# A change to a kernel

A Trainium2 kernel in Tile. Each change is traced through the code before it is run; then its result is given, and at the end why.

## The inputs

From the reference program:

~~~python
kernel_name = 'mk_xattn_seq_d4_seqx_r4_b829f0'
~~~

The reference program's inputs, by name, type and shape:

~~~text
x: float32 [8, 100, 512]
ctx_2048: float32 [8, 361, 512]
mask_Bx1xSxS2_ff0: float32 [8, 1, 100, 361]
L0_xattn_Wq: float32 [512, 512]
L0_xattn_bq: float32 [512]
L0_xattn_Wk: float32 [512, 128]
L0_xattn_bk: float32 [128]
L0_xattn_Wv: float32 [512, 128]
L0_xattn_bv: float32 [128]
L0_xattn_Wo: float32 [512, 512]
L0_xattn_bo: float32 [512]
L0_xattn_gamma: float32 [512]
L0_xattn_beta: float32 [512]
L1_xattn_ln1_w: float32 [512]
L1_xattn_ln1_b: float32 [512]
L1_xattn_ln2_w: float32 [512]
L1_xattn_ln2_b: float32 [512]
L1_xattn_maa_x: float32 [512]
L1_xattn_maa_w: float32 [512]
L1_xattn_maa_k: float32 [512]
L1_xattn_maa_v: float32 [512]
L1_xattn_maa_r: float32 [512]
L1_xattn_maa_g: float32 [512]
L1_xattn_maa_w1: float32 [512, 160]
L1_xattn_maa_w2: float32 [5, 32, 512]
L1_xattn_time_decay: float32 [512]
L1_xattn_decay_w1: float32 [512, 64]
L1_xattn_decay_w2: float32 [64, 512]
L1_xattn_faaaa: float32 [32, 16, 1]
L1_xattn_Wr: float32 [512, 512]
L1_xattn_Wk: float32 [512, 512]
L1_xattn_Wv: float32 [512, 512]
L1_xattn_Wg: float32 [512, 512]
L1_xattn_Wo: float32 [512, 512]
L1_xattn_gn_w: float32 [512]
L1_xattn_gn_b: float32 [512]
L1_xattn_fmaa_k: float32 [512]
L1_xattn_fmaa_r: float32 [512]
L1_xattn_fWk: float32 [512, 512]
L1_xattn_fWr: float32 [512, 512]
L1_xattn_fWv: float32 [512, 512]
L2_xattn_w_q: float32 [512, 512]
L2_xattn_w_k: float32 [512, 512]
L2_xattn_w_v: float32 [512, 512]
L2_xattn_w_o: float32 [512, 512]
L2_xattn_alpha: float32 []
L3_xattn_ln1_scale: float32 [512]
L3_xattn_ln1_offset: float32 [512]
L3_xattn_wq1: float32 [512, 2048]
L3_xattn_bq1: float32 [2048]
L3_xattn_wk1: float32 [512, 2048]
L3_xattn_bk1: float32 [2048]
L3_xattn_wv1: float32 [512, 2048]
L3_xattn_bv1: float32 [2048]
L3_xattn_wo1: float32 [2048, 512]
L3_xattn_bo1: float32 [512]
L3_xattn_bias_k1: float32 [1, 1, 16, 128]
L3_xattn_bias_v1: float32 [1, 1, 16, 128]
L3_xattn_ln2_scale: float32 [512]
L3_xattn_ln2_offset: float32 [512]
L3_xattn_wq2: float32 [512, 2048]
L3_xattn_bq2: float32 [2048]
L3_xattn_wk2: float32 [512, 2048]
L3_xattn_bk2: float32 [2048]
L3_xattn_wv2: float32 [512, 2048]
L3_xattn_bv2: float32 [2048]
L3_xattn_wo2: float32 [2048, 512]
L3_xattn_bo2: float32 [512]
L3_xattn_bias_k2: float32 [1, 1, 16, 128]
L3_xattn_bias_v2: float32 [1, 1, 16, 128]
L3_xattn_ln_mlp_scale: float32 [512]
L3_xattn_ln_mlp_offset: float32 [512]
L3_xattn_w_fc1: float32 [512, 2048]
L3_xattn_b_fc1: float32 [2048]
L3_xattn_w_fc2: float32 [2048, 512]
L3_xattn_b_fc2: float32 [512]
~~~

## The kernel

This version passes the check below. Parts that the changes do not touch are left out, as marked.

~~~python
from contextlib import ExitStack
import numpy as np
import concourse.bass as bass
import concourse.tile as tile
from concourse import mybir
from concourse._compat import with_exitstack
from concourse.masks import make_identity
F32 = mybir.dt.float32
AF = mybir.ActivationFunctionType
ALU = mybir.AluOpType
AX = mybir.AxisListType
PSUM = bass.MemoryType.PSUM
P = 128
B, L, C, S = 8, 100, 512, 361
T = B * L
NC = C // P
HB = B // 2
HT = HB * L
BLK = ((0, 128), (128, 128), (256, S - 256))
KB = 121
FLT_MAX = 3.4028234663852886e38
PV = [
# ... lines 23 to 33 left out
PV_AT, PV_N = {}, 0
# ... lines 35 to 37 left out
RV = [
# ... lines 39 to 41 left out
RV_AT, RV_N = {}, 0
# ... lines 43 to 46 left out
def kernel_body(ctx: ExitStack, tc: tile.TileContext, d: dict, out: bass.AP):
    nc = tc.nc
    const = ctx.enter_context(tc.tile_pool(name="const", bufs=1))
    xpool = ctx.enter_context(tc.tile_pool(name="xres", bufs=1))
    ident = const.tile([P, P], F32, tag="ident", name="ident")
    make_identity(nc, ident)
    pv = const.tile([P, PV_N], F32, tag="pv", name="pv")
    nc.sync.dma_start(out=pv, in_=d["pvec"])
    eps6 = const.tile([P, 1], F32, tag="eps6", name="eps6")
    nc.vector.memset(eps6, 1e-6)
    eps5 = const.tile([P, 1], F32, tag="eps5", name="eps5")
    nc.vector.memset(eps5, 1e-5)
    alpha = const.tile([P, 1], F32, tag="alpha", name="alpha")
    mv = const.tile([L, B, 2], F32, tag="mv", name="mv")
    rstd = const.tile([L, B], F32, tag="rstd", name="rstd")
    def col(name, c):
        at = PV_AT[name] + c
        return pv[:, at : at + 1]
    def row_bcast(dst, name, parts, lo=0, n=None):
        at, size = RV_AT[name]
        n = size if n is None else n
        nc.sync.dma_start(out=dst, in_=d["rvec"][0:1, at + lo : at + lo + n].to_broadcast([parts, n]))
    row_bcast(alpha, "L2_xattn_alpha", P)
    x = [xpool.tile([L, C], F32, tag=f"x{b}", name=f"x{b}") for b in range(B)]
    def load(pool, name, k, n, tag, lo=None):
        t = pool.tile([P, k, n], F32, tag=tag, name=tag)
        src = d[name] if lo is None else d[name][:, lo : lo + n]
        nc.sync.dma_start(out=t, in_=src.rearrange("(c p) n -> p c n", p=P))
        return t
    def mm_sum(dst, pairs):
        for i, (lt, r) in enumerate(pairs):
            nc.tensor.matmul(dst, lhsT=lt, rhs=r, start=(i == 0), stop=(i == len(pairs) - 1))
    def stats(pool, b, into=None):
        st = pool.tile([L, 6], F32, tag="bnst", name="bnst")
        nc.vector.bn_stats(st, x[b])
        nc.vector.bn_aggr((mv if into is None else into)[:, b, :], st)
    def finish_stats(eps):
        nc.scalar.activation(rstd, mv[:, :, 1], AF.Sqrt, bias=eps[:L], scale=1.0)
        nc.vector.reciprocal(rstd, rstd)
    def normalized(dst, b):
        nc.vector.tensor_scalar(
            dst, x[b], mv[:, b, 0:1], rstd[:, b : b + 1], ALU.subtract, ALU.mult
        )
    def layer_norm_half(dst, h, pool, psum, tag, scale, offset, bufs=2):
# ... lines 91 to 96 left out
        for i, b in enumerate(bs):
            t = pool.tile([L, C], F32, tag="xhat", name="xhat", bufs=bufs)
            normalized(t, b)
            pt = psum.tile([P, 512], F32, tag=tag, name="pt")
# ... lines 101 to 107 left out
    NH = 16
    prep = ctx.enter_context(tc.tile_pool(name="prep", bufs=1))
    def new_hT():
        return prep.tile([P, NC, HT], F32, tag="hT", name="hT")
    def prepare(layer, tmp, into):
        wx = prep.tile([P, NC, NH], F32, tag=f"wx{layer}", name="wx")
        hv = tmp.tile([NH, 3, P], F32, tag="hv", name="hv", bufs=1)
# ... lines 115 to 118 left out
        dkd = folded.tile([NH, P], F32, tag=f"dk{layer}", name="dkd")
        nc.sync.dma_start(out=dkd, in_=dk)
        nc.vector.tensor_tensor(hv[:, 1], dk, hv[:, 2], ALU.mult)
        ch = prep.tile([NH, 1], F32, tag=f"ch{layer}", name="ch")
        nc.vector.tensor_reduce(ch, hv[:, 1], AX.X, ALU.add)
        dv = prep.tile([P, NH], F32, tag=f"dv{layer}", name="dv")
        at, bt = PV_AT[f"L3_xattn_bias_v{layer}"], PV_AT[f"L3_xattn_bv{layer}"]
# ... lines 126 to 128 left out
        for h in range(NH + 2):
            if h < NH:
                wq = tmp.tile([P, NC, P], F32, tag="wqx", name="wqx", bufs=3)
                nc.sync.dma_start(out=wq, in_=d[f"L3_xattn_wq{layer}"][h])
                kb = tmp.tile([P, P], F32, tag="kb", name="kb", bufs=3)
# ... lines 134 to 146 left out
    folded = ctx.enter_context(tc.tile_pool(name="folded", bufs=1, space=bass.MemoryType.DRAM))
    carry = wctx.enter_context(tc.tile_pool(name="carry", bufs=1))
    mv1 = const.tile([L, B, 2], F32, tag="mv1", name="mv1")
    rstd1 = const.tile([L, B], F32, tag="rstd1", name="rstd1")
    groups = ((0, 1, 2, 3), (4, 5, 6), (7,))
    wpool = wctx.enter_context(tc.tile_pool(name="w", bufs=4))
    rows0, factors, UB = [], [], 2
    def fold_chunk(c, left, right, dst, pf, pool):
        mm_sum(pf, [(left[:, i, c * P : (c + 1) * P], right[:, i, :]) for i in range(NC)])
        t = pool.tile([P, C], F32, tag="rr", name="fo", bufs=1)
        nc.scalar.copy(t, pf)
        nc.sync.dma_start(out=dst[:, c, :], in_=t)
    wqk_d = folded.tile([P, NC, C], F32, tag="wqk", name="wqk_d")
    wvo_d = folded.tile([P, NC, C], F32, tag="wvo", name="wvo_d")
    with ExitStack() as es:
        p1 = es.enter_context(tc.tile_pool(name="l0_1", bufs=1))
        p2 = es.enter_context(tc.tile_pool(name="l0_2", bufs=2))
        p4 = es.enter_context(tc.tile_pool(name="l0_4", bufs=4))
        ps = es.enter_context(tc.tile_pool(name="l0_ps", bufs=2, space=PSUM))
        NPAIR, PROWS, QR = 4, 800, 115
        row_tiles = [(r, min(QR, PROWS - r)) for r in range(0, PROWS, QR)]
        HV = 17
        keys3 = (0, KB, S - KB)
        wk = load(p1, "L0_xattn_Wk", NC, P, "wk")
        qmask = p1.tile([P, 2], F32, tag="qmask", name="qmask")
        nc.sync.dma_start(out=qmask, in_=d["qmask"])
        kT = p1.tile([P, B, S], F32, tag="kT", name="kT")
        v = p1.tile([KB, B, 3, 8 * HV + 16], F32, tag="v", name="v")
        nc.gpsimd.memset(v, 1.0)
        qb = p1.tile([P, 4, 2], F32, tag="qb", name="qb")
# ... lines 177 to 179 left out
        wv = bv = wq = wo = xT = bo = gamma = beta = None
        turn0 = [0]
        def evict0(o, i):
            turn0[0] += 1
            if turn0[0] % 2:
                nc.scalar.copy(o, i)
            else:
                nc.vector.tensor_copy(o, i)
        def keys_values(b):
            cx = p2.tile([P, NC, S], F32, tag="cx", name="cx")
            nc.sync.dma_start(
                out=cx, in_=d["ctxT"][:, b * S : (b + 1) * S].rearrange("(c p) s -> p c s", p=P)
            )
            nonlocal wv, bv, wq, wo, xT, bo, gamma, beta
            if b == 0:
                wq = load(wpool, "L0_xattn_Wq", NC, C, "w")
                xT = p1.tile([P, NC, T], F32, tag="xT", name="xT")
                nc.sync.dma_start(out=xT, in_=d["xT"].rearrange("(c p) t -> p c t", p=P))
                wv = load(p1, "L0_xattn_Wv", NC, P, "wv")
                bv = p1.tile([P, P], F32, tag="bv", name="bv")
                row_bcast(bv, "L0_xattn_bv", P)
            if b == 1:
                for i in range(B):
                    nc.sync.dma_start(out=x[i], in_=d["x"][i])
                wo = load(wpool, "L0_xattn_Wo", NC, C, "w")
                bo = p1.tile([L, C], F32, tag="bo", name="bo")
                row_bcast(bo, "L0_xattn_bo", L)
                gamma = p1.tile([L, C], F32, tag="gamma", name="gamma")
                row_bcast(gamma, "L0_xattn_gamma", L)
                beta = p1.tile([L, C], F32, tag="beta", name="beta")
                row_bcast(beta, "L0_xattn_beta", L)
            if b == 2:
                factors.extend(load(wpool, f"L2_xattn_w_{j}", NC, C, "w") for j in "qk")
            pk = ps.tile([P, 512], F32, tag="av", name="pk")
            mm_sum(pk[:, :S], [(wk[:, c, :], cx[:, c, :]) for c in range(NC)])
            nc.scalar.activation(kT[:, b, :], pk[:, :S], AF.Identity, bias=col("L0_xattn_bk", 0), scale=1.0)
            yield
            pw = ps.tile([P, 512], F32, tag="av", name="pw")
            for k, lo in enumerate(keys3):
                mm_sum(pw[:KB, k * P : (k + 1) * P], [(cx[:, c, lo : lo + KB], wv[:, c, :]) for c in range(NC)])
            for k in range(3):
                nc.vector.tensor_tensor(
                    v[:, b, k, : 8 * HV].rearrange("p (h e) -> p h e", e=HV)[:, :, :16],
                    pw[:KB, k * P : (k + 1) * P].rearrange("p (h e) -> p h e", e=16),
                    bv[:KB].rearrange("p (h e) -> p h e", e=16),
                    ALU.add,
                )
            nc.gpsimd.memset(v[: 3 * KB - S, b, 2, :], 0.0)
        def queries(b, qz):
            for g in range(4):
                if g == 2:
                    yield
                pq = ps.tile([P, 512], F32, tag="av", name="pq")
                mm_sum(
                    pq[:, : 2 * L],
                    [(wq[:, c, g * P : (g + 1) * P], xT[:, c, b * L : (b + 2) * L]) for c in range(NC)],
                )
                src = pq[:, : 2 * L].rearrange("p (b l) -> p b l", l=L)
                nc.scalar.activation(
                    qz[:, :, 0, g, :], src, AF.Identity, bias=qb[:, g, 0:1], scale=qmask[:, 0:1]
                )
                nc.vector.tensor_scalar(
                    qz[:, :, 1, g, :], src, qmask[:, 1:2], qb[:, g, 1:2], ALU.mult, ALU.add
                )
        def masks(b):
            tiles = []
            for r0, n in row_tiles:
                mk = p2.tile([QR, S], F32, tag="mask", name="mask", bufs=6)
                tiles.append(mk)
                done, lo = 0, r0 % L
                while done < n:
                    m = min(n - done, L - lo)
                    nc.sync.dma_start(
                        out=mk[done : done + m], in_=d["mask_Bx1xSxS2_ff0"][b, 0, lo : lo + m]
                    )
                    done, lo = done + m, 0
            return tiles
        def scores(b, t, qz):
            r0, n = row_tiles[t]
            banks = []
            for p in range(NPAIR):
                ch = slice(32 * p, 32 * p + 32)
                sc = ps.tile([P, 512], F32, tag="sc", name="sc", bufs=4)
# ... lines 263 to 269 left out
        def softmaxed(t, sc, mk):
            n = row_tiles[t][1]
            pr = p4.tile([QR, S], F32, tag="pr", name="pr", bufs=6)
            nm = p4.tile([QR, 1], F32, tag="nm", name="nm", bufs=6)
            nc.vector.tensor_tensor_reduce(
                out=pr[:n], in0=sc[:n, :S], in1=mk[t][:n], scale=-1.0, scalar=FLT_MAX,
                op0=ALU.add, op1=ALU.min, accum_out=nm[:n],
            )
            nc.scalar.activation(pr[:n], pr[:n], AF.Exp, bias=nm[:n], scale=-1.0)
            return pr
        def turned(t, p, pr, at):
            r0, n = row_tiles[t]
            pt = ps.tile([P, 512], F32, tag="tp", name="pt")
            for k, lo in enumerate(keys3):
                nc.tensor.transpose(pt[:KB, k * n : (k + 1) * n], pr[:n, lo : lo + KB], ident[:n, :n])
            def copied():
                turn0[0] = p
                evict0(at[:, :, r0 : r0 + n], pt[:KB, : 3 * n].rearrange("p (k r) -> p k r", r=n))
            return copied
        def finish(bs):
            cols = slice(bs[0], bs[-1] + 1)
            nc.scalar.activation(rstd[:, cols], mv[:, cols, 1], AF.Sqrt, bias=eps6[:L], scale=1.0)
            nc.vector.reciprocal(rstd[:, cols], rstd[:, cols])
            for b in bs:
                yield
                nc.vector.scalar_tensor_tensor(x[b], x[b], mv[:, b, 0:1], gamma, ALU.subtract, ALU.mult)
                nc.vector.scalar_tensor_tensor(x[b], x[b], rstd[:, b : b + 1], beta, ALU.mult, ALU.add)
                stats(p2, b, mv1)
            nc.scalar.activation(rstd1[:, cols], mv1[:, cols, 1], AF.Sqrt, bias=eps5[:L], scale=1.0)
            nc.vector.reciprocal(rstd1[:, cols], rstd1[:, cols])
        def values(b, par, ats, y):
            av = ps.tile([P, 512], F32, tag="av", name="av")
            for k in range(3):
                for p in range(NPAIR):
                    lo = (2 * p + par) * HV
                    nc.tensor.matmul(
                        av[32 * p : 32 * p + 32, :HT], lhsT=v[:, b, k, lo : lo + 32],
                        rhs=ats[p][:, k, par * HT : (par + 1) * HT], start=(k == 0), stop=(k == 2),
                    )
            ac = p2.tile([P, HT], F32, tag="ac", name="ac", bufs=1)
            evict0(ac, av[:, :HT])
            yield
            pt = ps.tile([P, 512], F32, tag="av", name="pty")
            for g in range(4):
                nc.tensor.transpose(pt[:L, g * P : (g + 1) * P], ac[:, g * L : (g + 1) * L], ident)
            parts = pt[:L].rearrange("l (g p e) -> l g p e", g=4, e=32)
            rs = p2.tile([L, 4, NPAIR], F32, tag="rs", name="rs")
            nc.vector.reciprocal(rs, parts[:, :, :, 16])
            out4 = y.rearrange("l (p a g e) -> l a g p e", a=2, g=4, e=16)[:, par]
            nc.vector.tensor_tensor(
                out4, parts[:, :, :, :16], rs.unsqueeze(3).to_broadcast([L, 4, NPAIR, 16]), ALU.mult
            )
            if par == 0:
                return
            yield
            pt = ps.tile([P, 512], F32, tag="av", name="pty")
            for c in range(NC):
                nc.tensor.transpose(pt[:, c * L : (c + 1) * L], y[:, c * P : (c + 1) * P], ident[:L, :L])
            yT = p2.tile([P, NC, L], F32, tag="yT", name="yT", bufs=1)
            nc.scalar.copy(yT.rearrange("p c l -> p (c l)"), pt[:, :HT])
            yield
            po = ps.tile([P, 512], F32, tag="av", name="po")
            mm_sum(po[:L, :], [(yT[:, c, :], wo[:, c, :]) for c in range(NC)])
            nc.gpsimd.tensor_tensor(x[b], x[b], bo, ALU.add)
            nc.vector.tensor_tensor(x[b], po[:L, :], x[b], ALU.add)
            stats(p2, b)
            for bs in groups:
                if b == bs[-1]:
                    yield from finish(bs)
        steps, qzs = [], {}
        def advance():
            for g in list(steps):
                try:
                    next(g)
                except StopIteration:
                    steps.remove(g)
        def added_keys():
            for layer in (1, 2):
                yield from prepare(layer, p2, added)
        adding = added_keys()
        def first_rows():
            nb = carry.tile([L, UB], F32, tag="nb0", name="nb0")
            nc.vector.scalar_tensor_tensor(nb, mv1[:, :UB, 0], -1.0, rstd1[:, :UB], ALU.mult, ALU.mult)
            for b in range(UB):
                t = carry.tile([L, C], F32, tag="xhat", name="xhat", bufs=2)
                nc.scalar.activation(t, x[b], AF.Identity, scale=rstd1[:, b : b + 1], bias=nb[:, b : b + 1])
                rows0.append(t)
        def start(gen):
            steps.append(gen)
        def whole(gen):
            for _ in gen:
                pass
        def new_queries(b):
            qzs[b] = p2.tile([P, 2, 2, 4, L], F32, tag="qz", name="qz")
            return queries(b, qzs[b])
        ordered = {mybir.EngineType.PE, mybir.EngineType.DVE, mybir.EngineType.Activation}
        with tc.manual_schedule(engines=ordered):
            whole(keys_values(0))
            whole(new_queries(0))
            before = None
            for b in range(B):
                mk = masks(b)
                ats = [p2.tile([KB, 3, PROWS], F32, tag="at", name="at", bufs=4) for _ in range(NPAIR)]
                y = p2.tile([L, C], F32, tag="y", name="y", bufs=1)
                for t in range(len(row_tiles)):
                    banks = scores(b, t, qzs[b - b % 2])
                    if t == 1 and b > 0:
                        last = values(b - 1, 1, *late)
                        next(last)
                        start(last)
                    copies = []
                    if before is not None:
                        copies = [turned(before[0], p, before[1][p], before[2][p]) for p in range(2)]
                        copies[0]()
                    prs = [softmaxed(t, banks[p], mk) for p in range(NPAIR)]
                    for copied in copies[1:]:
                        copied()
# ... lines 387 to 389 left out
                    if before is not None:
                        for p in range(2, NPAIR):
                            turned(before[0], p, before[1][p], before[2][p])()
                    before = (t, prs, ats)
                    if b == B - 1 and t == 4:
                        first_rows()
                    if t == 1 and b + 1 < B:
                        start(keys_values(b + 1))
                    if t == 4:
                        start(values(b, 0, ats, y))
                    if t == 5 and b % 2 == 0 and b + 2 < B:
                        start(new_queries(b + 2))
                late = (ats, y)
            for p in range(NPAIR):
                if p == 0:
                    fold_chunk(0, *factors, wqk_d, ps.tile([P, 512], F32, tag="av", name="pf"), p2)
# ... lines 406 to 410 left out
    UT, L1 = UB * L, L + 1
    L1_ORDERED = {mybir.EngineType.PE}
    with ExitStack() as es:
        p1 = es.enter_context(tc.tile_pool(name="l1_1", bufs=1))
        pb = es.enter_context(tc.tile_pool(name="l1_2", bufs=2))
        ps = es.enter_context(tc.tile_pool(name="l1_ps", bufs=2, space=PSUM))
        early = ExitStack()
        pp1 = early.enter_context(tc.tile_pool(name="l1_3", bufs=1))
        rep = es.enter_context(tc.tile_pool(name="l1_rep", bufs=2, space=bass.MemoryType.DRAM))
        def const_tile(name, shape, src=None, pool=p1):
            t = pool.tile(shape, F32, tag=name, name=name)
            nc.sync.dma_start(out=t, in_=d[name] if src is None else src)
            return t
# ... lines 424 to 437 left out
        def bank(name="pm", tag="m", bufs=3):
            return ps.tile([P, 512], F32, tag=tag, name=name, bufs=bufs)
        def two(t):
            return t[:, : 2 * UT].rearrange("p (c t) -> p c t", c=2)
        def wide(name, bufs=5):
            return pp1.tile([P, NC, UT], F32, tag="mix", name=name, bufs=bufs)
        def split(t):
            return t.rearrange("p c (b l) -> p c b l", l=L)
        def normed(u, means, rs, scale, offset, out):
            if not out:
                out.append(pb.tile([P, NC, UT], F32, tag="xu", name="xu", bufs=3))
            xu = out[0]
            pair = [bank("pn") for _ in range(2)]
            us = slice(u * UB, (u + 1) * UB)
            nb = pb.tile([L, UB], F32, tag="nb", name="nb")
            nc.vector.scalar_tensor_tensor(nb, means[:, us, 0], -1.0, rs[:, us], ALU.mult, ALU.mult)
            for i in range(UB):
                b = u * UB + i
                if rows0:
                    t = rows0.pop(0)
                else:
                    t = carry.tile([L, C], F32, tag="xhat", name="xhat", bufs=2)
                    nc.scalar.activation(t, x[b], AF.Identity, scale=rs[:, b : b + 1], bias=nb[:, i : i + 1])
                for c in range(NC):
                    at = (c % 2) * UT + i * L
                    nc.tensor.transpose(pair[c // 2][:, at : at + L], t[:, c * P : (c + 1) * P], ident[:L, :L])
            for c in range(NC):
                nc.scalar.activation(
                    xu[:, c], two(pair[c // 2])[:, c % 2], AF.Identity, scale=col(scale, c), bias=col(offset, c)
                )
            yield
        def shifted(u, xu, which):
            sx = pb.tile([P, NC, UT], F32, tag="sx", name="sx")
            s4, d4 = split(xu), split(sx)
            nc.gpsimd.tensor_tensor(d4[:, :, :, 1:L], s4[:, :, :, 0 : L - 1], s4[:, :, :, 1:L], ALU.subtract)
            nc.gpsimd.tensor_tensor(
                d4[:, :, :, 0], first[:, which, :, u * UB : (u + 1) * UB], s4[:, :, :, 0], ALU.subtract
            )
            return sx
        def mixed_by(m, sx, xu, name):
            for c in range(NC):
                nc.vector.scalar_tensor_tensor(m[:, c], sx[:, c], col(name, c), xu[:, c], ALU.mult, ALU.add)
        def through(w, m, evict_to):
            for h in range(2):
                pp = bank("pp")
                for i in range(2):
                    c = 2 * h + i
                    mm_sum(two(pp)[:, i], [(w[:, k, c * P : (c + 1) * P], m[:, k]) for k in range(NC)])
                evict_to(slice(2 * h, 2 * h + 2), two(pp))
                yield
        def prescan(u, out):
            got = []
            yield from normed(u, mv1, rstd1, "L1_xattn_ln1_w", "L1_xattn_ln1_b", got)
            xu = got[0]
            sx = shifted(u, xu, 1)
            yield
            m = wide("mix")
# ... lines 495 to 500 left out
            ta = pp1.tile([P, UT], F32, tag="ta", name="ta", bufs=1)
            tb = pp1.tile([64, UT], F32, tag="tb", name="tb", bufs=1)[:32]
# ... lines 503 to 541 left out
            wT = pb.tile([P, NC, UB, L1], F32, tag="w", name="wT")
# ... lines 543 to 546 left out
            dt = pp1.tile([64, UT], F32, tag="tb", name="dt", bufs=1)
# ... lines 548 to 550 left out
            for which, lead in (("v", 0.0), ("k", 1.0)):
                t = pb.tile([P, NC, UB, L1], F32, tag=which, name=which)
# ... lines 553 to 557 left out
                if which == "v":
                    vd = rep.tile([NC, 8, 4, 4, UB * L1], F32, tag="vd", name="vd")
# ... lines 560 to 566 left out
            r = pb.tile([P, NC, UT], F32, tag="r", name="r")
# ... lines 568 to 585 left out
            g = pb.tile([P, NC, UT], F32, tag="g", name="g", bufs=2)
            out["g"] = g
            yield from through(wts["g"], mg, lambda cs, pp: nc.scalar.activation(g[:, cs], pp, AF.Silu))
        def decays(u, c):
            wd = pb.tile([P, 4, UB * L1], F32, tag="wd", name="wd", bufs=1)
            nc.scalar.copy(
                wd, ready[u]["w"][:, c].rearrange("p b l -> p (b l)").unsqueeze(1).to_broadcast([P, 4, UB * L1])
            )
            return wd
        def spread_values(u, c, i):
            va = pb.tile([P, 4, UB, L1], F32, tag="va", name="va", bufs=3)
            nc.sync.dma_start(
                out=va.rearrange("p q b l -> p (q b l)"),
                in_=ready[u]["vd"][c, :, i].rearrange("h q t -> h (q t)").unsqueeze(1).to_broadcast([8, 16, 4 * UB * L1]),
            )
            return va
        def to_psum(u, c, i, va):
            a = ps.tile([P, 2, 512], F32, tag="a", name="a")
            a = a.rearrange("p k n -> p (k n)")[:, : 4 * UB * L1]
            nc.scalar.copy(a, va.rearrange("p q b l -> p (q b l)"))
            nc.scalar.copy(a.rearrange("p (q l) -> p q l", l=L1)[:, :, 0], s0[:, c, u, i])
            return a
        def states(u, c, i, a, wd):
# ... lines 609 to 612 left out
            st = pb.tile([P, 4, UB, L1], F32, tag="st", name="st", bufs=3)
# ... lines 614 to 621 left out
        def gather_heads(i, st, py):
            for q in range(4):
                nc.tensor.matmul(
                    py[32 * q : 32 * q + 32].rearrange("p (b l) -> p b l", l=L), lhsT=gather[:, i], rhs=st[:, q], start=(i == 0), stop=(i == 3)
                )
        def own_token(u, c):
            k, r, v, y = (ready[u][j] for j in "krvy")
            pu = bank("pu")
            for i in range(2):
                ruk = pb.tile([P, UT], F32, tag="ruk", name="ruk")
# ... lines 632 to 639 left out
        def head_norms(u, c, py):
# ... lines 641 to 648 left out
            sq = pb.tile([P, 2, UT], F32, tag="sq", name="sq", bufs=1)
# ... lines 650 to 657 left out
        def after(u):
# ... lines 659 to 682 left out
            nc.scalar.activation(rstd[:, cols], mv[:, cols, 1], AF.Sqrt, bias=eps5[:L], scale=1.0)
            nc.vector.reciprocal(rstd[:, cols], rstd[:, cols])
            yield
            got = []
            yield from normed(u, mv, rstd, "L1_xattn_ln2_w", "L1_xattn_ln2_b", got)
            xu = got[0]
            sx = shifted(u, xu, 0)
            yield
            xk, xr, kk = y, sx, xu
# ... lines 692 to 696 left out
            for i, b in enumerate(bs):
# ... lines 698 to 700 left out
                rr = pb.tile([P, C], F32, tag="rr", name="rr", bufs=1)[:L]
# ... lines 702 to 709 left out
        def mixing(u, pool, wqk, wvo, tags):
            bs = range(u * UB, (u + 1) * UB)
            xT, qk = (pb.tile([P, NC * UB * n], F32, tag=tag, name=tag) for tag, n in tags)
            xT, qk = (t[:, : NC * UT].rearrange("p (c t) -> p c t", c=NC) for t in (xT, qk))
            loaded = []
            for b in bs:
                cx = pool.tile([P, NC, S], F32, tag="cx", name="cx")
# ... lines 717 to 719 left out
                cr = pool.tile([P, 3, C], F32, tag="cr", name="cr")
# ... lines 721 to 736 left out
            for i, b in enumerate(bs):
                sc = bank("sc")
                mm_sum(sc[:L, :S], [(qk[:, c, i * L : (i + 1) * L], loaded[i][0][:, c, :]) for c in range(NC)])
                nm = pool.tile([L, 1], F32, tag="nm", name="nm")
                nc.vector.tensor_reduce(nm, sc[:L, :S], AX.X, ALU.max, negate=True)
                pr = pool.tile([L, S], F32, tag="pr", name="pr")
                ss = pool.tile([L, 1], F32, tag="ss", name="ss")
# ... lines 744 to 748 left out
            for i, b in enumerate(bs):
# ... lines 750 to 754 left out
                at = pool.tile([P, 3, L], F32, tag="probT", name="probT")
# ... lines 756 to 776 left out
        NU, STEPS = B // UB, 4 * NC
        ready = [{} for _ in range(NU)]
        running = []
        def begin(gen, rate=1.0):
            running.append([gen, rate, 0.0])
        def advance():
            for item in list(running):
                item[2] += item[1]
                while item[2] > 0.99:
                    item[2] -= 1.0
                    try:
                        next(item[0])
                    except StopIteration:
                        running.remove(item)
                        break
        def last_norm(u):
            for b in range(u * UB, (u + 1) * UB):
                stats(pb, b)
            cols = slice(u * UB, (u + 1) * UB)
            nc.scalar.activation(rstd[:, cols], mv[:, cols, 1], AF.Sqrt, bias=eps5[:L], scale=1.0)
            nc.vector.reciprocal(rstd[:, cols], rstd[:, cols])
            yield
            dst = third[3][:, :, u * UT : (u + 1) * UT]
            yield from normed(u, mv, rstd, "L3_xattn_ln1_scale", "L3_xattn_ln1_offset", [dst])
        def first_unit():
            yield from mixing(0, *third[:3], (("r", L), ("w", L1)))
            yield from last_norm(0)
        def following(u):
            yield
            yield
            yield
            yield from after(u)
            if u > 0:
                yield from mixing(u, *third[:3], (("r", L), ("w", L1)) if u % 2 == 0 else (("v", L1), ("k", L1)))
            if u == 1:
                yield from last_norm(1)
        third = []
        with tc.manual_schedule(engines=L1_ORDERED):
# ... lines 815 to 824 left out
            for n in range(NU * STEPS + 1):
                u, c, i = n // STEPS, n % STEPS // 4, n % 4
                if u < NU:
                    if n % STEPS == 0:
                        ready[u]["y"] = pb.tile([P, NC, UT], F32, tag="y", name="y")
                        ready[u]["sd"] = pb.tile([P, UT], F32, tag="sd", name="sd", bufs=1)
                    if n in (9, 11, 13, 15):
                        fold_chunk((n - 9) // 2, *others, wvo_d, bank("pf"), pb)
                    if n == 15:
                        wfr = load(p1, "L1_xattn_fWr", NC, C, "wfr")
                        wfv = load(p1, "L1_xattn_fWv", NC, C, "wfv")
                    if n % STEPS == STEPS // 2 and u + 2 < NU:
                        begin(preparing[u + 1])
# ... lines 838 to 849 left out
                if late is not None:
                    lu, lc, li, lst = late
                    if lc % 2 == 0 and li == 0:
                        py = ps.tile([P, 512], F32, tag="py", name="py", bufs=1)
# ... lines 854 to 859 left out
                if n == 3 * STEPS - 3:
                    assert not any(item[0] in preparing for item in running)
                    early.close()
                    third.append(es.enter_context(tc.tile_pool(name="l2", bufs=2)))
                    for src in (wqk_d, wvo_d):
                        t = wpool.tile([P, NC, C], F32, tag="w", name="w")
# ... lines 866 to 873 left out
    ROWS = NH * L
    TR = 124
    tiles_of_rows = [(r, min(TR, ROWS - r)) for r in range(0, ROWS, TR)]
    NT = len(tiles_of_rows)
    blocks = (range(0, 3), range(3, 6), range(6, 9), range(9, 13))
    qscale = 1.0 / float(np.sqrt(np.float32(P)))
    with ExitStack() as es:
        big = es.enter_context(tc.tile_pool(name="l3_big", bufs=1))
        p2 = es.enter_context(tc.tile_pool(name="l3_2", bufs=2))
        p4 = es.enter_context(tc.tile_pool(name="l3_4", bufs=3))
        one = es.enter_context(tc.tile_pool(name="l3_1", bufs=1))
        pw = es.enter_context(tc.tile_pool(name="l3_w", bufs=4))
        ps = es.enter_context(tc.tile_pool(name="l3_ps", bufs=2, space=PSUM))
        dram = es.enter_context(tc.tile_pool(name="l3_dram", bufs=2, space=bass.MemoryType.DRAM))
        qz = big.tile([P, HB, NC, ROWS], F32, tag="qz", name="qz")
        probs = [big.tile([P, 3 * KB], F32, tag=f"pr{i}", name=f"pr{i}") for i in range(3)]
# ... lines 890 to 892 left out
        def evict(o, i):
            turn[0] += 1
            if turn[0] % 2:
                nc.scalar.copy(o, i)
            else:
                nc.vector.tensor_copy(o, i)
        def head_tile(name, layer, h, tag, shape):
            t = pw.tile(shape, F32, tag=tag, name=tag)
            nc.sync.dma_start(out=t, in_=d[f"L3_xattn_{name}{layer}"][h])
            return t
        def added_scores(hT, er, wx, ch):
            pe = ps.tile([P, 512], F32, tag="sc", name="pe")
            mm_sum(pe[:NH, :HT], [(wx[:, c, :], hT[:, c, :]) for c in range(NC)])
            eT = p2.tile([NH, HT], F32, tag="q", name="eT", bufs=3)
            nc.vector.tensor_scalar(eT, pe[:NH, :HT], ch, qscale, ALU.add, ALU.mult)
            ed = dram.tile([HB, ROWS], F32, tag="ed", name="ed")
# ... lines 909 to 915 left out
            pt = ps.tile([P, 512], F32, tag="sc", name="pt")
            nc.tensor.transpose(pt[:TR, : NT * HB], er, ident[: NT * HB, : NT * HB])
            ep = p2.tile([TR, NT * HB], F32, tag="ep", name="ep", bufs=1)
            nc.vector.tensor_copy(ep, pt[:TR, : NT * HB])
            return ep
        def project_queries(layer, hT, added):
            ep, ahead = None, None
            er = p2.tile([NT * HB, TR], F32, tag="er", name="er", bufs=1)
            nc.gpsimd.memset(er, 0.0)
            def through_keys(h, q, wk):
                for c in range(NC):
                    pk = ps.tile([P, 512], F32, tag=("mm", "sc")[c % 2], name="pk", bufs=2)
                    nc.tensor.matmul(pk[:, :HT], lhsT=wk[:, c * P : (c + 1) * P], rhs=q, start=True, stop=True)
                    evict(qz[:, :, c, h * L : (h + 1) * L], pk[:, :HT].rearrange("p (b l) -> p b l", l=L))
            for h in range(NH):
                wq = head_tile("wq", layer, h, "wa", [P, NC, P])
                wk = head_tile("wk", layer, h, "wb", [P, C])
                pq = ps.tile([P, 512], F32, tag="z", name="pq", bufs=2)
                mm_sum(pq[:, :HT], [(wq[:, c, :], hT[:, c, :]) for c in range(NC)])
                q = p2.tile([P, HT], F32, tag="q", name="q", bufs=3)
# ... lines 936 to 945 left out
        def attend(b, i, ep, pd):
            cT = p2.tile([P, NC, S], F32, tag="cT", name="cT")
            nc.sync.dma_start(out=cT, in_=d["ctxTb"][b])
            cr = p2.tile([KB, 3, C], F32, tag="cr", name="cr")
            nc.sync.dma_start(out=cr, in_=d["ctxR"][b])
            for block in blocks:
                r0 = tiles_of_rows[block[0]][0]
                n = sum(tiles_of_rows[t][1] for t in block)
                at = p2.tile([KB, 3, 484], F32, tag="at", name="at")
                for t in block:
                    lo, r = tiles_of_rows[t]
                    sc = ps.tile([P, 512], F32, tag="sc", name="sc")
# ... lines 958 to 960 left out
                    nm = p4.tile([P, 1], F32, tag="nm", name="nm")
                    nc.vector.tensor_reduce(nm[:r], sc[:r, : S + 1], AX.X, ALU.max, negate=True)
                    pr = probs[(i * NT + t) % 3]
                    ss = p4.tile([P, 1], F32, tag="ss", name="ss")
# ... lines 965 to 969 left out
                    pt = ps.tile([P, 512], F32, tag="tp", name="pt")
# ... lines 971 to 978 left out
                for c in range(NC):
                    pz = ps.tile([P, 512], F32, tag="z", name="pz")
# ... lines 981 to 988 left out
        def project_outputs(layer, half, pd, dv):
            oT = big.tile([P, NC, HT], F32, tag="oT", name="oT")
            heads, wos = [], []
            for h in range(NH):
                wv = head_tile("wv", layer, h, "wa", [P, NC, P])
                wos.append(head_tile("wo", layer, h, "wb", [P, C]))
                u = p2.tile([P, HB, L], F32, tag="u", name="u")
# ... lines 996 to 1001 left out
                pa = ps.tile([P, 512], F32, tag="mm", name="pa", bufs=2)
                mm_sum(pa[:, :HT], [(wv[:, c, :], qz[:, :, c, h * L : (h + 1) * L]) for c in range(NC)])
                aT = p2.tile([P, HT], F32, tag="aT", name="aT", bufs=3)
                nc.vector.tensor_tensor(aT, pa[:, :HT], u.rearrange("p b l -> p (b l)"), ALU.add)
                heads.append(aT)
                if h % 2 == 1:
                    for c in range(NC):
                        po = ps.tile([P, 512], F32, tag="mm", name="po", bufs=2)
# ... lines 1010 to 1019 left out
            for i in range(HB):
                b = half * HB + i
                pt = ps.tile([P, 512], F32, tag="tp", name="pt")
# ... lines 1023 to 1025 left out
        def normalize(layer, half):
            hT = new_hT()
            layer_norm_half(hT, half, p2, ps, "tp", f"L3_xattn_ln{layer}_scale", f"L3_xattn_ln{layer}_offset")
            return hT
        steps = [(layer, half) for layer in (1, 2) for half in range(2)]
        hT = third[3]
        for n, (layer, half) in enumerate(steps):
            wx, ch, dv = added[layer]
            ep = project_queries(layer, hT, (wx, ch))
            pd = dram.tile([HB, ROWS], F32, tag="pd", name="pd")
# ... lines 1036 to 1039 left out
    FF = 2048
    with ExitStack() as es:
        p1 = es.enter_context(tc.tile_pool(name="mlp_1", bufs=1))
        p2 = es.enter_context(tc.tile_pool(name="mlp_2", bufs=2))
        p4 = es.enter_context(tc.tile_pool(name="mlp_4", bufs=4))
        ps = es.enter_context(tc.tile_pool(name="mlp_ps", bufs=2, space=PSUM))
        w1 = [load(p1, "L3_xattn_w_fc1", NC, C, f"fc1_{i}", lo=i * C) for i in range(FF // C)]
        w2 = p1.tile([P, FF // P, C], F32, tag="fc2", name="fc2")
        nc.sync.dma_start(out=w2, in_=d["L3_xattn_w_fc2"].rearrange("(c p) n -> p c n", p=P))
        halves = [hT, p1.tile([P, NC, HT], F32, tag="hT1", name="hT1")]
        for h in range(2):
# ... lines 1051 to 1055 left out
            gT = p2.tile([P, FF // P, HT], F32, tag="gT", name="gT")
            for f in range(FF // P):
                i, lo = f // NC, (f % NC) * P
                pp = ps.tile([P, 512], F32, tag="a", name="pp", bufs=4)
                mm_sum(pp[:, :HT], [(w1[i][:, c, lo : lo + P], halves[h][:, c, :]) for c in range(NC)])
                nc.scalar.activation(gT[:, f, :], pp[:, :HT], AF.Gelu, bias=col("L3_xattn_b_fc1", f), scale=1.0)
            for c in range(NC):
                cs = slice(c * P, (c + 1) * P)
                po = ps.tile([P, 512], F32, tag="b", name="po")
                mm_sum(po[:, :HT], [(w2[:, f, cs], gT[:, f, :]) for f in range(FF // P)])
                oT = p2.tile([P, HT], F32, tag="oT", name="oT")
                nc.scalar.activation(oT, po[:, :HT], AF.Identity, bias=col("L3_xattn_b_fc2", c), scale=1.0)
                pt = ps.tile([P, 512], F32, tag="t", name="pt")
# ... lines 1069 to 1085 left out
    def by_group(w):
        return w.reshape(-1, 8, 4, 16).transpose(0, 2, 1, 3).reshape(-1, C)
# ... lines 1088 to 1094 left out
        rows = [a[f"L3_xattn_{n}{i}"].reshape(16, P) for n in ("bias_k", "bk", "bq")]
# ... lines 1096 to 1104 left out
    def by_key(w):
        return w.reshape(-1, NC, 8, 16).transpose(0, 1, 3, 2).reshape(-1, C)
# ... lines 1107 to 1135 left out
def kernel(**inputs):
# ... lines 1137 to 1140 left out
    for name, arr in _layouts(inputs).items():
        arrays[f"in_{name}"] = arr
        aps[name] = nc.dram_tensor(f"in_{name}", arr.shape, mybir.dt.from_np(arr.dtype), kind="ExternalInput").ap()
    out = nc.dram_tensor("out_0", (B, L, C), F32, kind="ExternalOutput").ap()
# ... lines 1145 to 1149 left out
~~~

## The check

Each version is built for the chip and then run in the instruction-level simulator with its race detector on. The run must end, and the outputs must be finite and agree with the reference within bounds. A version can fail by a data race, a semaphore race, a deadlock, NaN or inf, wrong values, a read of memory that it has not written, or a refusal by the build. The simulator fills memory that was never written with NaN and refuses most reads of bytes that still belong to an earlier tile. Tile gives a tile its slot at its first write; tiles of one tag take their slots in the order in which the code first writes them, while other ready work may be reordered; a deadlock over slots is found when the kernel is built. The race detector takes semaphore waits and drains, with what follows from them, as order. Queue order serves between TensorE's matmuls and transposes, except in the row-tile case below; on another engine it does not order a compute instruction's write after an earlier compute instruction's read, whatever the distance. It also counts as data races, when nothing orders them, two engines on one PSUM bank and 32-partition quadrant, reads included; two matmuls from different row tiles of one tiling mode into one bank and quadrant; and two Pool instructions in which different Q7 cores both read or both write the same 16 partitions, the cores being counted from each operand's start partition. A wait on an engine's compute instruction covers its earlier compute instructions. Most reads of SBUF or PSUM bytes last written under another tensor's name are refused, padding included.

## Change 1, to the kernel above

~~~diff
--- before.py
+++ after.py
@@ -185,20 +185,34 @@
                 nc.scalar.copy(o, i)
             else:
                 nc.vector.tensor_copy(o, i)
-        def keys_values(b):
+        contexts = {}
+        def keys(b):
             cx = p2.tile([P, NC, S], F32, tag="cx", name="cx")
             nc.sync.dma_start(
                 out=cx, in_=d["ctxT"][:, b * S : (b + 1) * S].rearrange("(c p) s -> p c s", p=P)
             )
-            nonlocal wv, bv, wq, wo, xT, bo, gamma, beta
+            contexts[b] = cx
+            nonlocal wq, xT
             if b == 0:
                 wq = load(wpool, "L0_xattn_Wq", NC, C, "w")
                 xT = p1.tile([P, NC, T], F32, tag="xT", name="xT")
-                nc.sync.dma_start(out=xT, in_=d["xT"].rearrange("(c p) t -> p c t", p=P))
+                rows = d["xT"].rearrange("(c p) t -> p c t", p=P)
+                nc.sync.dma_start(out=xT[:, :, : 2 * L], in_=rows[:, :, : 2 * L])
+            if b == 2:
+                factors.extend(load(wpool, f"L2_xattn_w_{j}", NC, C, "w") for j in "qk")
+            pk = ps.tile([P, 512], F32, tag="av", name="pk")
+            mm_sum(pk[:, :S], [(wk[:, c, :], cx[:, c, :]) for c in range(NC)])
+            nc.scalar.activation(kT[:, b, :], pk[:, :S], AF.Identity, bias=col("L0_xattn_bk", 0), scale=1.0)
+        def key_values(b):
+            cx = contexts.pop(b)
+            nonlocal wv, bv, wo, bo, gamma, beta
+            if b == 0:
                 wv = load(p1, "L0_xattn_Wv", NC, P, "wv")
                 bv = p1.tile([P, P], F32, tag="bv", name="bv")
                 row_bcast(bv, "L0_xattn_bv", P)
-            if b == 1:
+                nc.sync.dma_start(
+                    out=xT[:, :, 2 * L :], in_=d["xT"].rearrange("(c p) t -> p c t", p=P)[:, :, 2 * L :]
+                )
                 for i in range(B):
                     nc.sync.dma_start(out=x[i], in_=d["x"][i])
                 wo = load(wpool, "L0_xattn_Wo", NC, C, "w")
@@ -208,12 +222,6 @@
                 row_bcast(gamma, "L0_xattn_gamma", L)
                 beta = p1.tile([L, C], F32, tag="beta", name="beta")
                 row_bcast(beta, "L0_xattn_beta", L)
-            if b == 2:
-                factors.extend(load(wpool, f"L2_xattn_w_{j}", NC, C, "w") for j in "qk")
-            pk = ps.tile([P, 512], F32, tag="av", name="pk")
-            mm_sum(pk[:, :S], [(wk[:, c, :], cx[:, c, :]) for c in range(NC)])
-            nc.scalar.activation(kT[:, b, :], pk[:, :S], AF.Identity, bias=col("L0_xattn_bk", 0), scale=1.0)
-            yield
             pw = ps.tile([P, 512], F32, tag="av", name="pw")
             for k, lo in enumerate(keys3):
                 mm_sum(pw[:KB, k * P : (k + 1) * P], [(cx[:, c, lo : lo + KB], wv[:, c, :]) for c in range(NC)])
@@ -225,22 +233,18 @@
                     ALU.add,
                 )
             nc.gpsimd.memset(v[: 3 * KB - S, b, 2, :], 0.0)
-        def queries(b, qz):
-            for g in range(4):
-                if g == 2:
-                    yield
-                pq = ps.tile([P, 512], F32, tag="av", name="pq")
-                mm_sum(
-                    pq[:, : 2 * L],
-                    [(wq[:, c, g * P : (g + 1) * P], xT[:, c, b * L : (b + 2) * L]) for c in range(NC)],
-                )
-                src = pq[:, : 2 * L].rearrange("p (b l) -> p b l", l=L)
-                nc.scalar.activation(
-                    qz[:, :, 0, g, :], src, AF.Identity, bias=qb[:, g, 0:1], scale=qmask[:, 0:1]
-                )
-                nc.vector.tensor_scalar(
-                    qz[:, :, 1, g, :], src, qmask[:, 1:2], qb[:, g, 1:2], ALU.mult, ALU.add
-                )
+        def queries(b, g):
+            if g == 0:
+                qzs[b] = p2.tile([P, 2, 2, 4, L], F32, tag="qz", name="qz")
+            qz = qzs[b]
+            pq = ps.tile([P, 512], F32, tag="av", name="pq")
+            mm_sum(
+                pq[:, : 2 * L],
+                [(wq[:, c, g * P : (g + 1) * P], xT[:, c, b * L : (b + 2) * L]) for c in range(NC)],
+            )
+            src = pq[:, : 2 * L].rearrange("p (b l) -> p b l", l=L)
+            nc.scalar.activation(qz[:, :, 0, g, :], src, AF.Identity, bias=qb[:, g, 0:1], scale=qmask[:, 0:1])
+            nc.vector.tensor_scalar(qz[:, :, 1, g, :], src, qmask[:, 1:2], qb[:, g, 1:2], ALU.mult, ALU.add)
         def masks(b):
             tiles = []
             for r0, n in row_tiles:
@@ -283,7 +287,7 @@
             for k, lo in enumerate(keys3):
                 nc.tensor.transpose(pt[:KB, k * n : (k + 1) * n], pr[:n, lo : lo + KB], ident[:n, :n])
             def copied():
-                turn0[0] = p
+                turn0[0] = p // 3
                 evict0(at[:, :, r0 : r0 + n], pt[:KB, : 3 * n].rearrange("p (k r) -> p k r", r=n))
             return copied
         def finish(bs):
@@ -351,21 +355,16 @@
             nb = carry.tile([L, UB], F32, tag="nb0", name="nb0")
             nc.vector.scalar_tensor_tensor(nb, mv1[:, :UB, 0], -1.0, rstd1[:, :UB], ALU.mult, ALU.mult)
             for b in range(UB):
-                t = carry.tile([L, C], F32, tag="xhat", name="xhat", bufs=2)
+                t = carry.tile([L, C], F32, tag=f"xhat{b}", name="xhat")
                 nc.scalar.activation(t, x[b], AF.Identity, scale=rstd1[:, b : b + 1], bias=nb[:, b : b + 1])
                 rows0.append(t)
         def start(gen):
             steps.append(gen)
-        def whole(gen):
-            for _ in gen:
-                pass
-        def new_queries(b):
-            qzs[b] = p2.tile([P, 2, 2, 4, L], F32, tag="qz", name="qz")
-            return queries(b, qzs[b])
         ordered = {mybir.EngineType.PE, mybir.EngineType.DVE, mybir.EngineType.Activation}
         with tc.manual_schedule(engines=ordered):
-            whole(keys_values(0))
-            whole(new_queries(0))
+            keys(0)
+            for g in range(4):
+                queries(0, g)
             before = None
             for b in range(B):
                 mk = masks(b)
@@ -380,25 +379,26 @@
                     copies = []
                     if before is not None:
                         copies = [turned(before[0], p, before[1][p], before[2][p]) for p in range(2)]
-                        copies[0]()
+                        for copied in copies:
+                            copied()
                     prs = [softmaxed(t, banks[p], mk) for p in range(NPAIR)]
-                    for copied in copies[1:]:
-                        copied()
                     if b > 0:
                         next(adding, None)
                     advance()
+                    if t == 0:
+                        key_values(b)
+                    if t == 4 and b + 1 < B:
+                        keys(b + 1)
+                    if t in (2, 6) and b - b % 2 + 2 < B:
+                        queries(b - b % 2 + 2, b % 2 * 2 + t // 6)
                     if before is not None:
                         for p in range(2, NPAIR):
                             turned(before[0], p, before[1][p], before[2][p])()
                     before = (t, prs, ats)
                     if b == B - 1 and t == 4:
                         first_rows()
-                    if t == 1 and b + 1 < B:
-                        start(keys_values(b + 1))
                     if t == 4:
                         start(values(b, 0, ats, y))
-                    if t == 5 and b % 2 == 0 and b + 2 < B:
-                        start(new_queries(b + 2))
                 late = (ats, y)
             for p in range(NPAIR):
                 if p == 0:
@@ -443,28 +443,29 @@
             return pp1.tile([P, NC, UT], F32, tag="mix", name=name, bufs=bufs)
         def split(t):
             return t.rearrange("p c (b l) -> p c b l", l=L)
-        def normed(u, means, rs, scale, offset, out):
-            if not out:
-                out.append(pb.tile([P, NC, UT], F32, tag="xu", name="xu", bufs=3))
-            xu = out[0]
-            pair = [bank("pn") for _ in range(2)]
+        def normed(u, means, rs, scale, offset, out, tag, ahead=True):
             us = slice(u * UB, (u + 1) * UB)
-            nb = pb.tile([L, UB], F32, tag="nb", name="nb")
+            nb = pb.tile([L, UB], F32, tag=f"nb{tag}", name="nb", bufs=1)
             nc.vector.scalar_tensor_tensor(nb, means[:, us, 0], -1.0, rs[:, us], ALU.mult, ALU.mult)
             for i in range(UB):
                 b = u * UB + i
                 if rows0:
                     t = rows0.pop(0)
                 else:
-                    t = carry.tile([L, C], F32, tag="xhat", name="xhat", bufs=2)
+                    t = carry.tile([L, C], F32, tag=tag, name="xhat", bufs=1)
                     nc.scalar.activation(t, x[b], AF.Identity, scale=rs[:, b : b + 1], bias=nb[:, i : i + 1])
+                    if ahead:
+                        yield
+                if not out:
+                    out.append(pb.tile([P, NC, UT], F32, tag="xu", name="xu", bufs=3))
+                pn = bank("pn")
                 for c in range(NC):
-                    at = (c % 2) * UT + i * L
-                    nc.tensor.transpose(pair[c // 2][:, at : at + L], t[:, c * P : (c + 1) * P], ident[:L, :L])
-            for c in range(NC):
-                nc.scalar.activation(
-                    xu[:, c], two(pair[c // 2])[:, c % 2], AF.Identity, scale=col(scale, c), bias=col(offset, c)
-                )
+                    nc.tensor.transpose(pn[:, c * L : (c + 1) * L], t[:, c * P : (c + 1) * P], ident[:L, :L])
+                for c in range(NC):
+                    nc.scalar.activation(
+                        out[0][:, c, i * L : (i + 1) * L], pn[:, c * L : (c + 1) * L], AF.Identity,
+                        scale=col(scale, c), bias=col(offset, c),
+                    )
             yield
         def shifted(u, xu, which):
             sx = pb.tile([P, NC, UT], F32, tag="sx", name="sx")
@@ -487,7 +488,7 @@
                 yield
         def prescan(u, out):
             got = []
-            yield from normed(u, mv1, rstd1, "L1_xattn_ln1_w", "L1_xattn_ln1_b", got)
+            yield from normed(u, mv1, rstd1, "L1_xattn_ln1_w", "L1_xattn_ln1_b", got, "xhat1")
             xu = got[0]
             sx = shifted(u, xu, 1)
             yield
@@ -684,7 +685,7 @@
             nc.vector.reciprocal(rstd[:, cols], rstd[:, cols])
             yield
             got = []
-            yield from normed(u, mv, rstd, "L1_xattn_ln2_w", "L1_xattn_ln2_b", got)
+            yield from normed(u, mv, rstd, "L1_xattn_ln2_w", "L1_xattn_ln2_b", got, "xhat0")
             xu = got[0]
             sx = shifted(u, xu, 0)
             yield
@@ -797,7 +798,7 @@
             nc.vector.reciprocal(rstd[:, cols], rstd[:, cols])
             yield
             dst = third[3][:, :, u * UT : (u + 1) * UT]
-            yield from normed(u, mv, rstd, "L3_xattn_ln1_scale", "L3_xattn_ln1_offset", [dst])
+            yield from normed(u, mv, rstd, "L3_xattn_ln1_scale", "L3_xattn_ln1_offset", [dst], "xhat1", False)
         def first_unit():
             yield from mixing(0, *third[:3], (("r", L), ("w", L1)))
             yield from last_norm(0)
@@ -834,7 +835,7 @@
                         wfr = load(p1, "L1_xattn_fWr", NC, C, "wfr")
                         wfv = load(p1, "L1_xattn_fWv", NC, C, "wfv")
                     if n % STEPS == STEPS // 2 and u + 2 < NU:
-                        begin(preparing[u + 1])
+                        begin(preparing[u + 1], 1.1)
                     if i == 0:
                         wd = decays(u, c)
                     if n + 2 < NU * STEPS:
~~~

### Trace

Step 1. Hunks in order.
- `keys_values` becomes `keys` (cx, wq, first 2L columns of xT, L2 factors, pk, kT) and `key_values` (wv, bv, rest of xT, x, wo, bo, gamma, beta, pw, v), joined by the dict `contexts`. Tags cx, w, av.
- `queries(b, g)` handles one group per call and makes qz at g == 0. `copied` sets `turn0[0] = p // 3`.
- `first_rows` uses tags xhat0 and xhat1; `whole` and `new_queries` go.
- The main loop calls key_values at t == 0, keys(b+1) at t == 4, queries at t in (2, 6); both first copies precede softmaxed.
- `normed` uses one bank per batch, tags by parameter with bufs=1, and a yield between activation and transposes. Its three callers pass tags.
- `begin(preparing[u + 1], 1.1)`.

Step 2. cx slots and `contexts`. keys(0) runs before the loop and key_values(0) at b=0, t=0. keys(1) runs at b=0, t=4; key_values(1) at b=1, t=0; keys(7) at b=6, t=4; key_values(7) at b=7, t=0. Each pop follows its store, and with bufs=2 at most one cx is live when the next is written. `keys` assigns wq and xT under `nonlocal`; `key_values` only reads xT, which is a closure read. Closed.

Step 3. Are kT and v written before use? scores(b, 0) needs kT[:, b], written at t=4 of b-1 (or before the loop). `values(b, 0, ...)` starts at t=4 after `advance()`, so its first matmul comes at t=5; v[:, b] was written at t=0. values(b, 1) begins in b+1. The Pool memset of two partitions of v still follows the DVE adds in the code. Order holds for b=0, a middle b and b=7.

Step 4. xT in two DMAs: columns 0..199 in keys(0), 200..799 in key_values(0). queries(0, g) reads 0..199; queries(2, 0) at b=0, t=2 reads 200..399, after the second DMA in the code at t=0. queries(6, ...) reads 600..799. Both source and destination are three-dimensional with matching sizes. All bytes are covered.

Step 5. Query schedule. row_tiles starts at 0, 115, ..., 690, hence seven tiles, t = 0..6. At b=0: t=2 gives g = 0 + 2//6 = 0, t=6 gives g = 1. At b=1: g = 2 and 3. So qzs[2] is complete at b=1, t=6, before scores(2, 0). At b=4 and 5, qzs[6] is filled; at b=6 the target 8 is not below 8. qz has two slots: qzs[4] is first written at b=2, t=2, after the last scores reading qzs[0] at b=1, t=6. qzs is defined before the calls. No gap appears.

Step 6. wpool with four slots: wq, then wo (key_values(0)), then the two factors (keys(2), at b=1, t=4). Order of first writes is unchanged, and x, bo, gamma and beta only load earlier. Holds.

Step 7. Could the ordered PE, DVE and Activation streams wait on each other in a circle through av, tp, pr or at? Each of pk, pw, pq allocates one av bank and evacuates it before the next piece; none spans a yield. The tp tag has two banks: turned(0) and turned(1) fill both, their copies follow at once, then turned(2) and turned(3) come after. p = 0, 1, 2 give turn0 = 1 and ScalarE; p = 3 gives 2 and VectorE. The ScalarE copies wait for transposes of the previous tile's pr, whose exps are earlier on that queue. New at tiles are first written at t=1, after the matmuls of `next(last)` that free the old ones. No circle.

Step 8. y, ac and yT have one slot. values(b, 0) runs at t=5 and t=6; values(b-1, 1) occupies t=1 to t=3 for these tiles. They do not overlap, and that timing was not altered.

Step 9. Removed helpers: are `whole` or `new_queries` used elsewhere? Printed lines show none remaining. Source lines 406-410 and 815-824 are left out, so nothing is concluded about them.

Step 10. normed arithmetic. pn holds four transposes at columns c*100, up to 400 of 512, one 2 KiB bank. The Trainium skill's PSUM page says packed transposes all carrying the first flag are harmless because nothing accumulates; here each is read whole afterwards. Output `out[0][:, c, i*L:(i+1)*L]` over c = 0..3 and i = 0, 1 covers all of xu's 200 columns, or the dst slice of hT for u = 0, 1, columns 0..399. Bias and scale are [128, 1] columns. Legal for ScalarE.

Step 11. xhat tags with one slot, held over a yield: could two holders meet? In one generator, i=1's activation comes after i=0's transposes in the code, so the slot frees. rows0 fills xhat0 and xhat1; unit 0 pops both with no yield between. prescan uses xhat1; preparing[1] begins at n=8 and preparing[2] at n=24, each finishing normed within a few ticks. last_norm also uses xhat1, but needs third, filled after the assert at n == 45 that no preparing generator is running, and passes `ahead=False`. after(u) alone uses xhat0; successive units start about 16 ticks apart, though `after` is partly left out. For printed lines no tile is held while another first write of its tag is placed ahead of its transposes.

Step 12. nb: tags nbxhat0 and nbxhat1, one slot each, against two slots of one tag before; carry's two xhat tiles likewise. Bytes are unchanged. nb's later reads are ScalarE activations in the same generator, and ScalarE is not ordered by hand in this phase. The m tag is asked for one bank at a time, less than the pair before.

Step 13. Do the two extra yields break the assert at n = 45? A preparing generator begun at n=24 gets about 21 advances. At 1.1 each, the accumulator reaches 23.1 and gives 23 nexts instead of 21, exactly two more. 22 advances give 24 instead of 22. The first preparing generator's rate is in left-out lines, so its deadline near n = 14 (the lookahead for vd) cannot be checked. It stays as a risk.

Step 14. `after(u)` also lengthens by two ticks. y, sx and xu are reused there; y(u+2) is allocated at n = 32 for u = 0, about 15 ticks after following(0) begins. The middle is left out; no circle is shown.

Step 15. Weighing. No printed line leads to a fault. The riskiest access is the one-slot xhat1 tile held across a yield; it is closed by the assert on `preparing` before `third` is filled and by `ahead=False` in last_norm. The remaining doubt is pacing of generators in lines not printed. The forecast is that it passes.

Verdict before the run: it passes the check (chance of passing: 77 in 100).

### Result

The version passed the check. It also gave the right result on a Trainium2 chip.

## Why change 1 passed

A near version read memory that it had not written, or went out of bounds:

~~~text
RuntimeError: Attempt to read data for sbuf tensor xT_127 (id: 30) accessed memory that's uninitialized
~~~

From that version to this one:

~~~diff
--- before.py
+++ after.py
@@ -193,5 +193,5 @@
             )
             contexts[b] = cx
-            nonlocal wv, bv, wq, wo, xT, bo, gamma, beta
+            nonlocal wq, xT
             if b == 0:
                 wq = load(wpool, "L0_xattn_Wq", NC, C, "w")
@@ -199,5 +199,16 @@
                 rows = d["xT"].rearrange("(c p) t -> p c t", p=P)
                 nc.sync.dma_start(out=xT[:, :, : 2 * L], in_=rows[:, :, : 2 * L])
-            if b == 1:
+            if b == 2:
+                factors.extend(load(wpool, f"L2_xattn_w_{j}", NC, C, "w") for j in "qk")
+            pk = ps.tile([P, 512], F32, tag="av", name="pk")
+            mm_sum(pk[:, :S], [(wk[:, c, :], cx[:, c, :]) for c in range(NC)])
+            nc.scalar.activation(kT[:, b, :], pk[:, :S], AF.Identity, bias=col("L0_xattn_bk", 0), scale=1.0)
+        def key_values(b):
+            cx = contexts.pop(b)
+            nonlocal wv, bv, wo, bo, gamma, beta
+            if b == 0:
+                wv = load(p1, "L0_xattn_Wv", NC, P, "wv")
+                bv = p1.tile([P, P], F32, tag="bv", name="bv")
+                row_bcast(bv, "L0_xattn_bv", P)
                 nc.sync.dma_start(
                     out=xT[:, :, 2 * L :], in_=d["xT"].rearrange("(c p) t -> p c t", p=P)[:, :, 2 * L :]
@@ -212,16 +223,4 @@
                 beta = p1.tile([L, C], F32, tag="beta", name="beta")
                 row_bcast(beta, "L0_xattn_beta", L)
-            if b == 2:
-                factors.extend(load(wpool, f"L2_xattn_w_{j}", NC, C, "w") for j in "qk")
-            pk = ps.tile([P, 512], F32, tag="av", name="pk")
-            mm_sum(pk[:, :S], [(wk[:, c, :], cx[:, c, :]) for c in range(NC)])
-            nc.scalar.activation(kT[:, b, :], pk[:, :S], AF.Identity, bias=col("L0_xattn_bk", 0), scale=1.0)
-        def key_values(b):
-            cx = contexts.pop(b)
-            nonlocal wv, bv
-            if b == 0:
-                wv = load(p1, "L0_xattn_Wv", NC, P, "wv")
-                bv = p1.tile([P, P], F32, tag="bv", name="bv")
-                row_bcast(bv, "L0_xattn_bv", P)
             pw = ps.tile([P, 512], F32, tag="av", name="pw")
             for k, lo in enumerate(keys3):
~~~

The version holds because columns 200..799 of `xT` are asked for before any query reads them. The call order at b = 0 is: `keys(0)` loads `xT[:, :, : 2 * L]`, columns 0..199; t = 0 calls `key_values(0)`, whose `if b == 0:` branch issues the DMA into `xT[:, :, 2 * L :]`; t = 2 calls `queries(2, 0)`, whose matmuls read `xT[:, c, b * L : (b + 2) * L]`, columns 200..399. With the write ahead of the read in the code, Tile derives the wait.

In the near version the same DMA stood in `keys` under `if b == 1:`, and its `key_values` loaded only `wv` and `bv`. The diff between the two versions leaves the main loop alone, so `keys(1)` came at t = 4, two tiles after `queries(2, 0)`. The read was then traced with no earlier write to depend on. The message names tensor `xT_127` as uninitialized; it does not name the reader, which is likely that first query matmul.

The deciding rule comes from the check and the message: a version can fail by a read of bytes not yet written. The order itself comes from the code. The version also gave the right result on the chip.

The trace in hindsight. Step 4 decided it: it set the second `xT` DMA at t = 0 against the first read of columns 200..399 at t = 2, the pair that broke the near version. Recounted: seven row tiles, the query groups of step 5, the six `pr` slots, the assert at n = 45, and 23 nexts from 21 advances at 1.1. Step 15 ranked the `xhat1` tile held across a yield as riskiest; no run shows it breaking. Steps 11, 13 and 14 rested partly on left-out lines: where `after` begins, the first preparing generator's rate, and the 15- and 16-tick spacings. The pass settles the pacing doubts of steps 13 and 14 for this version.

To carry over. When one load is split into a first part and a rest, and its consumers are rescheduled by tile index, find the first call that reads the rest and check that the call issuing the second DMA comes earlier in the code.
